# Seven kept panels instead of six: SBUF ring layout, second-pass schedule, half block at the end and start-up loads reworked

A Trainium2 kernel in raw Bass, reviewed for correctness before it was run.

## The reference

~~~python
import numpy as np
import jax
import jax.numpy as jnp
def _softmax(x, axis=-1):
    return jax.nn.softmax(x, axis=axis)
def _gelu(x):
    return jax.nn.gelu(x, approximate=True)
def _silu(x):
    return jax.nn.silu(x)
def _sigmoid(x):
    return jax.nn.sigmoid(x)
def _layernorm(x, axis=-1, eps=1e-05):
    m = jnp.mean(x, axis=axis, keepdims=True)
    v = jnp.var(x, axis=axis, keepdims=True)
    return (x - m) / jnp.sqrt(v + eps)
def _scatter_add(tgt, idx, src, axis=0):
    return tgt.at[idx].add(src)
def _segment_sum(src, seg, n):
    return jax.ops.segment_sum(src, seg, n)
kernel_name = 'mk_adj_resnorm_d1_adj_r2_19b1af'
def setup_inputs(seed: int=0):
    np.random.seed(seed)
    _w = jnp.asarray
    def _rec_inputs():
        import jax
        import jax.numpy as jnp
        _gk = jax.random.key(seed)
        x = 0.0001732 + 1 * jax.random.normal(jax.random.fold_in(_gk, 1), (5120, 64), jnp.float32)
        _a = jax.random.bernoulli(jax.random.fold_in(_gk, 2), 0.00078125, (5120, 5120))
        _a = jnp.logical_or(_a, jnp.swapaxes(_a, -1, -2))
        _a = jnp.logical_or(_a, jnp.eye(5120, dtype=bool))
        _af = _a.astype(jnp.float32)
        _af = _af * jax.random.uniform(jax.random.fold_in(_gk, 3), (5120, 5120), jnp.float32, 0.05, 0.02)
        adj = _af
        return (x, adj)
    x, adj = _rec_inputs()
    def _L0_gnn_setup():
        import jax, jax.numpy as jnp
        import numpy as np
        N_USERS = 2048
        N_ITEMS = 3072
        EMB = 64
        LN_EPS = 1e-05
        key = jax.random.key(seed)
        ks = jax.random.split(key, 10)
        N = N_USERS + N_ITEMS
        ego = jax.random.normal(ks[0], (N, EMB), jnp.float32)
        adj = (jax.random.uniform(ks[1], (N, N), jnp.float32) < 0.01).astype(jnp.float32) * 0.02
        xav = float(np.sqrt(6.0 / (EMB + EMB)))
        W_u = jax.random.uniform(ks[2], (EMB, EMB), jnp.float32, -xav, xav)
        W_i = jax.random.uniform(ks[3], (EMB, EMB), jnp.float32, -xav, xav)
        diag_u = jax.random.uniform(ks[4], (N_USERS,), jnp.float32, 0.99, 1.01)
        diag_i = jax.random.uniform(ks[5], (N_ITEMS,), jnp.float32, 0.99, 1.01)
        par_u = jax.random.uniform(ks[6], (2,), jnp.float32, 0.0, 0.99)
        par_i = jax.random.uniform(ks[7], (2,), jnp.float32, 0.0, 0.99)
        ln_gamma = jnp.ones((EMB,), jnp.float32)
        ln_beta = jnp.zeros((EMB,), jnp.float32)
        return {'ego_embeddings': ego, 'adj': adj, 'W_u': W_u, 'diag_u': diag_u, 'par_u': par_u, 'W_i': W_i, 'diag_i': diag_i, 'par_i': par_i, 'ln_gamma': ln_gamma, 'ln_beta': ln_beta}
    _L0_gnn_all = _L0_gnn_setup()
    _L0_gnn_in = {k: v for k, v in _L0_gnn_all.items() if k in ('W_u', 'diag_u', 'par_u', 'W_i', 'diag_i', 'par_i', 'ln_gamma', 'ln_beta')}
    del _L0_gnn_all
    return {'x': x, 'adj': adj, 'L0_gnn_W_u': _L0_gnn_in['W_u'], 'L0_gnn_diag_u': _L0_gnn_in['diag_u'], 'L0_gnn_par_u': _L0_gnn_in['par_u'], 'L0_gnn_W_i': _L0_gnn_in['W_i'], 'L0_gnn_diag_i': _L0_gnn_in['diag_i'], 'L0_gnn_par_i': _L0_gnn_in['par_i'], 'L0_gnn_ln_gamma': _L0_gnn_in['ln_gamma'], 'L0_gnn_ln_beta': _L0_gnn_in['ln_beta']}
def reference(x, adj, L0_gnn_W_u, L0_gnn_diag_u, L0_gnn_par_u, L0_gnn_W_i, L0_gnn_diag_i, L0_gnn_par_i, L0_gnn_ln_gamma, L0_gnn_ln_beta):
    import jax
    import jax.numpy as jnp
    def _L0_gnn_ref(ego_embeddings, adj, W_u, diag_u, par_u, W_i, diag_i, par_i, ln_gamma, ln_beta):
        import jax, jax.numpy as jnp
        import numpy as np
        N_USERS = 2048
        N_ITEMS = 3072
        EMB = 64
        LN_EPS = 1e-05
        nu = diag_u.shape[0]
        res = ego_embeddings
        ego_u = ego_embeddings[:nu]
        ego_i = ego_embeddings[nu:]
        u = par_u[0] * par_u[1] * (diag_u[:, None] * ego_u @ W_u) + ego_u
        i = par_i[0] * par_i[1] * (diag_i[:, None] * ego_i @ W_i) + ego_i
        e = jnp.concatenate([u, i], axis=0)
        h = adj @ (adj.T @ e)
        mu = jnp.mean(h, axis=-1, keepdims=True)
        var = jnp.var(h, axis=-1, keepdims=True)
        out = (h - mu) * jax.lax.rsqrt(var + LN_EPS) * ln_gamma + ln_beta + res
        return out
    x = _layernorm(x + _L0_gnn_ref(x, adj, L0_gnn_W_u, L0_gnn_diag_u, L0_gnn_par_u, L0_gnn_W_i, L0_gnn_diag_i, L0_gnn_par_i, L0_gnn_ln_gamma, L0_gnn_ln_beta), axis=-1)
    return x
_drawn_inputs = setup_inputs
def setup_inputs(seed=0):
    import zlib
    import numpy as np
    out = dict(_drawn_inputs(seed))
    spreads = {'L0_gnn_ln_gamma': (1.0, 0.2), 'L0_gnn_ln_beta': (0.0, 0.1)}
    factors = {'L0_gnn_diag_u': 8.0, 'L0_gnn_W_i': 6.067, 'L0_gnn_diag_i': 8.0}
    for name, (base, spread) in spreads.items():
        noise = np.random.default_rng([zlib.crc32(name.encode()), seed]).standard_normal(out[name].shape)
        drawn = base * np.exp(spread * noise) if base else spread * noise
        out[name] = jnp.asarray(drawn.astype(out[name].dtype))
    for name, factor in factors.items():
        out[name] = (out[name] * factor).astype(out[name].dtype)
    return out
~~~

## The kernel before

This version passed the check below.

~~~python
from contextlib import ExitStack
import concourse.bass as bass
from concourse import mybir
F32 = mybir.dt.float32
ALU = mybir.AluOpType
ACT = mybir.ActivationFunctionType
P = 128
Q = 32
SLABS = 4
EPS = 1e-05
def gnn_layer(nc, x, adj, weights, diags, vectors, constants, n_users, out):
    N, D = x.shape
    NT = N // P
    NU = n_users // P
    KEPT = 6
    RING = 3
    SLAB = N // SLABS
    BANKS = N // 2 // 512
    GROUPS = SLAB // P
    PIECES = 5
    PG = GROUPS // PIECES
    PC = SLAB // PIECES
    ROWS = 256
    R = ROWS // Q
    RAW = R * PC
    NBLOCKS = N // ROWS
    NB = (NT - KEPT) * P // ROWS
    TS = 4
    TW = 4 * ROWS
    TPB = ROWS // P
    assert D == 64 and NT - KEPT == 11 * RING + 1 and NB == 2 * KEPT + 5
    LOOPED = (NT - KEPT) // RING
    with ExitStack() as ctx:
        def sb(name, shape):
            return ctx.enter_context(nc.sbuf_tensor(name, shape, F32))
        def sem(name):
            return ctx.enter_context(nc.semaphore(name))
        ring = sb("ring", [P, RING * N])
        t_at = PIECES * RAW
        kt_at = t_at + TS * TW
        yt_sb = ring[:, t_at:t_at + BANKS * 512]
        kept = sb("kept", [P, KEPT * N])
        x_all = sb("x_all", [P, NT * D])
        y_sb = sb("y_sb", [P, 2 * BANKS * 4 * D])
        const_sb = sb("const_sb", [P, P + D])
        ident = const_sb[:, 0:P]
        fold_sb = const_sb[:, P:P + D]
        vec_sb = sb("vec_sb", [P, 2 * D + 4])
        gamma_sb = vec_sb[:, 0:D]
        beta_sb = vec_sb[:, D:2 * D]
        par = vec_sb[:, 2 * D:2 * D + 4]
        small = sb("small", [P, 2 * 512])
        xd = [small[:, s * P:(s + 1) * P] for s in range(3)]
        xt = [small[:, (3 + s) * P:(4 + s) * P] for s in range(3)]
        e_sb = [small[:, 6 * P + s * D:6 * P + (s + 1) * D] for s in range(3)]
        wz = sb("wz", [P, D + 3 * NT])
        w_sb = wz[:, 0:D]
        du = wz[:, D:D + NT]
        di = wz[:, D + NT:D + 2 * NT]
        cf = wz[:, D + 2 * NT:D + 3 * NT]
        z_sb = [wz[:, r * D:(r + 1) * D] for r in range(TPB)]
        z_k = sb("z_k", [P, D])
        z_sb = z_sb + [z_k[:, :]]
        ht_sb = sb("ht_sb", [P, (TPB + 1) * P])
        stat = sb("stat", [P, 40])
        par_prod = stat[:, 0:2]
        eps = stat[:, 39:40]
        ss = stat[:, 0:3]
        sd = stat[:, 3:6]
        rstd = stat[:, 6:9]
        bn = [stat[:, 9 + 6 * r:15 + 6 * r] for r in range(3)]
        mv = stat[:, 27:33]
        sd2 = stat[:, 33:36]
        rstd2 = stat[:, 36:39]
        bank = [ctx.enter_context(nc.psum_tensor(f"bank{b}", [P, 512], F32)) for b in range(8)]
        xt_ps, e_ps = bank[5], bank[6]
        h_ps = [bank[0], bank[1]]
        hk_ps = bank[2]
        kt_ps = [bank[3], bank[4]]
        hp_ps = bank[5]
        junk_ps = bank[6]
        yt_back = [bank[5], bank[6], bank[7], bank[0], bank[1]]
        const_in = sem("const_in")
        diag_in = sem("diag_in")
        x_in = sem("x_in")
        x_rest_in = sem("x_rest_in")
        panel_in = [sem(f"panel_in{s}") for s in range(RING)]
        kept_in = [sem(f"kept_in{s}") for s in range(KEPT)]
        zeroed = sem("zeroed")
        diag_t = sem("diag_t")
        factors = sem("factors")
        xd_ready = sem("xd_ready")
        xt_turned = sem("xt_turned")
        xt_ready = sem("xt_ready")
        xw_ready = sem("xw_ready")
        e_ready = sem("e_ready")
        x2_ready = sem("x2_ready")
        panel_used = sem("panel_used")
        yt_done = sem("yt_done")
        yt_out_v = sem("yt_out_v")
        yt_out_a = sem("yt_out_a")
        y_turned = sem("y_turned")
        y_out_v = sem("y_out_v")
        y_out_a = sem("y_out_a")
        raw_in = [sem(f"raw_in{q}") for q in range(PIECES)]
        t_ready = sem("t_ready")
        t_used = sem("t_used")
        ks_ready = sem("ks_ready")
        kt_turned = sem("kt_turned")
        kt_ready = sem("kt_ready")
        kt_used = sem("kt_used")
        ht_ready = sem("ht_ready")
        hp_ready = sem("hp_ready")
        ss_ready = sem("ss_ready")
        sd_ready = sem("sd_ready")
        rstd_ready = sem("rstd_ready")
        z_scaled = sem("z_scaled")
        z_ready = sem("z_ready")
        bn_ready = sem("bn_ready")
        mv_ready = sem("mv_ready")
        sd2_ready = sem("sd2_ready")
        rstd2_ready = sem("rstd2_ready")
        out_ready = sem("out_ready")
        stored = sem("stored")
        block = ctx.enter_context(nc.Block())
        adj_panels = adj.rearrange("(b p s) c -> b s p c", p=P, s=TPB)
        x_blocks = x.rearrange("(b p s) d -> p b (s d)", p=P, s=TPB)
        out_blocks = out.rearrange("(b p s) d -> p b (s d)", p=P, s=TPB)
        x_by_block = x_all[:, :].rearrange("p (b c) -> p b c", b=NBLOCKS)
        adj_slabs = adj.rearrange("(b i r) (g c) -> b g i r c", i=Q, r=R, g=SLABS)
        def moving(panel, k, half):
            return panel.rearrange("p (g k m h c) -> p k h g m c", g=SLABS, k=BANKS, m=2, h=2)[:, k, half]
        def of_slabs(ap):
            return ap.rearrange("p (g a j) -> p g a j", g=SLABS, j=Q)
        def by_slab(ap):
            return ap.rearrange("p (a g j) -> p g a j", g=SLABS, j=Q)
        def slot(s):
            return ring[:, s * N:(s + 1) * N]
        def kept_slot(s):
            return kept[:, s * N:(s + 1) * N]
        def y_of(group, u, half):
            at = ((2 * group + u) * 2 + half) * D
            return y_sb[:, at:at + D]
        def t_slot(n):
            return ring[:, t_at + (n % TS) * TW:t_at + (n % TS + 1) * TW]
        def kt_slot(n):
            return ring[:, kt_at + (n % 2) * 512:kt_at + (n % 2 + 1) * 512]
        def ks_slot(n):
            return small[:, (n % 2) * 512:(n % 2 + 1) * 512]
        def x_tile(t):
            return x_all[:, bass.ds(t * D, D)]
        def rounds(eng, visit):
            visit(0, 0, 0, False)
            visit(1, 1, None, True)
            with eng.Fori(1, KEPT) as i:
                visit(2 * i, 0, i, True)
                visit(2 * i + 1, 1, None, True)
            with eng.Fori(KEPT, NB // 2) as i:
                visit(2 * i, 0, None, True)
                visit(2 * i + 1, 1, None, True)
            visit(NB - 1, 0, None, True)
        @block.sync
        def _(sp):
            sp.dma_start(x_by_block[:, 0:2], x_blocks[:, 0:2]).then_inc(x_in, 16)
            sp.dma_start(slot(0), adj_panels[0, 0]).then_inc(panel_in[0], 16)
            sp.dma_start(slot(1), adj_panels[0, 1]).then_inc(panel_in[1], 16)
            sp.dma_start(x_by_block[:, 2:], x_blocks[:, 2:]).then_inc(x_rest_in, 16)
            sp.dma_start(slot(2), adj_panels[1, 0]).then_inc(panel_in[2], 16)
            with sp.Fori(0, (LOOPED - 1) // TPB) as i:
                for u in range(RING * TPB):
                    t = RING + u
                    sp.wait_ge(panel_used, RING * TPB * i + (t - RING + 1))
                    sp.dma_start(slot(t % RING),
                                 adj_panels[bass.ds(RING * i + t // TPB, 1), t % TPB].rearrange("b p c -> (b p) c")
                                 ).then_inc(panel_in[t % RING], 16)
            t = RING * LOOPED
            sp.wait_ge(panel_used, t - RING + 1)
            sp.dma_start(slot(0), adj_panels[t // TPB, t % TPB]).then_inc(panel_in[0], 16)
            for s in range(KEPT):
                t = NT - KEPT + s
                sp.dma_start(kept_slot(s), adj_panels[t // TPB, t % TPB]).then_inc(kept_in[s], 16)
            def load(b, parity, k, after):
                for q in range(PIECES):
                    if after:
                        sp.wait_ge(t_ready, (b - 1) * GROUPS + PG * (q + 1))
                    for g in range(SLABS):
                        dst = ring[Q * g:Q * (g + 1), q * RAW:(q + 1) * RAW]
                        src = adj_slabs[bass.ds(b, 1), g, :, :, q * PC:(q + 1) * PC]
                        sp.dma_start(dst.rearrange("i (r c) -> i r c", r=R),
                                     src.rearrange("b i r c -> (b i) r c")).then_inc(raw_in[q], 16)
            sp.wait_ge(panel_used, NT - KEPT)
            rounds(sp, load)
        @block.gpsimd
        def _(pool):
            nc.gpsimd.memset(wz[:, D:D + 2 * NT], 0.0).then_inc(zeroed, 1)
            def stage(b, parity, k, after):
                if k is None:
                    return
                if not after:
                    pool.wait_ge(yt_done, BANKS)
                panel = kept[:, bass.ds(k * N, N)].rearrange("p (g n a j) -> p n g a j", g=SLABS, n=GROUPS, j=Q)
                for n in range(GROUPS):
                    if after or n >= 2:
                        pool.wait_ge(kt_turned, k * GROUPS + n - 1)
                    nc.gpsimd.tensor_copy(by_slab(ks_slot(n)), panel[:, n]).then_inc(ks_ready, 1)
            rounds(pool, stage)
        @block.scalar
        def _(act):
            act.dma_start(ht_sb[0:NBLOCKS, 0:ROWS], diags).then_inc(diag_in, 16)
            act.dma_start(const_sb[:, :], constants).then_inc(diag_in, 16)
            act.dma_start(vec_sb[:, :], vectors.to_broadcast([P, 2 * D + 4])).then_inc(const_in, 16)
            act.dma_start(w_sb, weights).then_inc(const_in, 16)
            def turn_out(t, s, first=False):
                act.wait_ge(xt_turned, t + 1)
                if not first:
                    act.wait_ge(xw_ready, t - 2)
                nc.scalar.copy(xt[s], xt_ps[:, 0:P]).then_inc(xt_ready, 1)
            for s in range(3):
                turn_out(s, s, first=True)
            with act.Fori(1, NT // 3) as i:
                for s in range(3):
                    turn_out(3 * i + s, s)
            turn_out(NT - 1, (NT - 1) % 3)
            for k in range(3, BANKS):
                act.wait_ge(yt_done, k + 1)
                nc.scalar.copy(by_slab(yt_sb[:, k * 512:(k + 1) * 512]), of_slabs(bank[k][:, :])).then_inc(yt_out_a, 1)
            for k in (1, 3):
                act.wait_ge(y_turned, k + 1)
                nc.scalar.copy(y_sb[:, k * 512:(k + 1) * 512], yt_back[k][:, :]).then_inc(y_out_a, 1)
            def kept_out(k, n, early):
                act.wait_ge(kt_turned, k * GROUPS + n + 1)
                if not early:
                    act.wait_ge(kt_used, k * GROUPS + n - 1)
                nc.scalar.copy(kt_slot(n), kt_ps[n % 2][:, :]).then_inc(kt_ready, 1)
            def norm_copy(b, parity, tiles):
                act.wait_ge(t_used, (b + 1) * GROUPS)
                if tiles > TPB:
                    act.wait_ge(kt_used, (with_kept[0] + 1) * GROUPS)
                if not_first(b):
                    act.wait_ge(hp_ready, b)
                if tiles > TPB:
                    nc.scalar.copy(ht_sb[:, TPB * P:(TPB + 1) * P], hk_ps[:, 0:P])
                nc.scalar.copy(ht_sb[:, 0:ROWS].rearrange("p (i r) -> p r i", r=R),
                               h_ps[parity][:, 0:ROWS].rearrange("p (r i) -> p r i", r=R)).then_inc(ht_ready, 1)
            def norm_first(b, tiles):
                act.wait_ge(hp_ready, b + 1)
                if not_first(b):
                    act.wait_ge(rstd_ready, b)
                for r in range(tiles):
                    last = nc.scalar.activation(junk_ps[:, r * D:(r + 1) * D], hp_ps[:, r * D:(r + 1) * D],
                                                ACT.Square, accum_out=ss[:, r:r + 1])
                last.then_inc(ss_ready, 1)
                act.wait_ge(ss_ready, b + 1)
                nc.scalar.activation(sd[:, 0:tiles], ss[:, 0:tiles], ACT.Sqrt, bias=eps,
                                     scale=1.0 / D).then_inc(sd_ready, 1)
            def norm_second(b, tiles):
                act.wait_ge(mv_ready, b + 1)
                if not_first(b):
                    act.wait_ge(rstd2_ready, b)
                nc.scalar.activation(sd2[:, 0:tiles], mv[:, 1:2 * tiles:2], ACT.Sqrt,
                                     bias=eps).then_inc(sd2_ready, 1)
            def store(b):
                act.wait_ge(out_ready, b + 1)
                act.dma_start(out_blocks[:, bass.ds(b, 1)], x_by_block[:, bass.ds(b, 1)]).then_inc(stored, 16)
                if isinstance(b, int) and b == NB - 2:
                    act.dma_start(out_blocks[:, NB:NBLOCKS], x_by_block[:, NB:NBLOCKS]).then_inc(stored, 16)
            def evacuate(b, parity, k, after):
                prev = b - 1
                tiles = TPB + 1 if parity and with_kept[0] is not None else TPB
                if after:
                    norm_copy(prev, 1 - parity, tiles)
                for n in range(GROUPS if k is not None else 4):
                    if k is not None:
                        kept_out(k, n, early=not after and n < 2)
                    if after and n == 3:
                        norm_first(prev, tiles)
                    if after and n == (5 if k is not None else 3):
                        norm_second(prev, tiles)
                    if after and n == (8 if k is not None else 3):
                        store(prev)
                with_kept[0] = k
            with_kept = [None]
            def not_first(b):
                return not (isinstance(b, int) and b == 0)
            rounds(act, evacuate)
            norm_copy(NB - 1, 0, TPB)
            norm_first(NB - 1, TPB)
            norm_second(NB - 1, TPB)
            store(NB - 1)
            act.wait_ge(stored, 16 * (NB + 1))
        @block.vector
        def _(dve):
            nc.vector.memset(eps, EPS).then_inc(factors, 1)
            dve.wait_ge(const_in, 16 * 2)
            dve.wait_ge(zeroed, 1)
            nc.vector.tensor_tensor(par_prod, par[:, 0:4:2], par[:, 1:4:2], ALU.mult).then_inc(factors, 1)
            dve.wait_ge(factors, 2)
            nc.vector.tensor_copy(cf[:, 0:NU], par_prod[:, 0:1].to_broadcast([P, NU]))
            nc.vector.tensor_copy(cf[:, NU:NT], par_prod[:, 1:2].to_broadcast([P, NT - NU]))
            dve.wait_ge(diag_t, 1)
            diag_ps = xt_ps[:, 0:NT].rearrange("p (s b) -> p b s", s=TPB)
            nc.vector.tensor_copy(du[:, 0:NU].rearrange("p (b s) -> p b s", s=TPB), diag_ps[:, 0:NU // TPB])
            nc.vector.tensor_copy(di[:, NU:NT].rearrange("p (b s) -> p b s", s=TPB),
                                  diag_ps[:, NU // TPB:]).then_inc(factors, 1)
            dve.wait_ge(factors, 3)
            dve.wait_ge(x_in, 16)
            def embed(t, s, first=False):
                if not first:
                    dve.wait_ge(xt_turned, t - 2)
                nc.vector.tensor_scalar(xd[s][:, 0:D], x_tile(t), du[:, bass.ds(t, 1)], None, ALU.mult)
                nc.vector.tensor_scalar(xd[s][:, D:2 * D], x_tile(t), di[:, bass.ds(t, 1)], None,
                                        ALU.mult).then_inc(xd_ready, 1)
                dve.wait_ge(xw_ready, t + 1)
                if not first:
                    dve.wait_ge(panel_used, t - 2)
                nc.vector.scalar_tensor_tensor(out=e_sb[s], in0=e_ps[:, 0:D], scalar=cf[:, bass.ds(t, 1)],
                                               in1=x_tile(t), op0=ALU.mult, op1=ALU.add).then_inc(e_ready, 1)
                dve.wait_ge(e_ready, t + 1)
                nc.vector.scalar_tensor_tensor(out=x_tile(t), in0=x_tile(t), scalar=2.0, in1=beta_sb,
                                               op0=ALU.mult, op1=ALU.add).then_inc(x2_ready, 1)
            for s in range(3):
                embed(s, s, first=True)
            dve.wait_ge(x_rest_in, 16)
            with dve.Fori(1, NT // 3) as i:
                for s in range(3):
                    embed(3 * i + s, s)
            embed(NT - 1, (NT - 1) % 3)
            for k in range(3):
                dve.wait_ge(yt_done, k + 1)
                nc.vector.tensor_copy(by_slab(yt_sb[:, k * 512:(k + 1) * 512]), of_slabs(bank[k][:, :])).then_inc(yt_out_v, 1)
            for k in (0, 2, 4):
                dve.wait_ge(y_turned, k + 1)
                nc.vector.tensor_copy(y_sb[:, k * 512:(k + 1) * 512], yt_back[k][:, :]).then_inc(y_out_v, 1)
            def norm_first(b, tiles):
                dve.wait_ge(sd_ready, b + 1)
                nc.vector.reciprocal(rstd[:, 0:tiles], sd[:, 0:tiles]).then_inc(rstd_ready, 1)
                dve.wait_ge(rstd_ready, b + 1)
                for r in range(tiles):
                    last = nc.vector.scalar_tensor_tensor(
                        out=z_sb[r], in0=hp_ps[:, r * D:(r + 1) * D], scalar=rstd[:, r:r + 1],
                        in1=gamma_sb, op0=ALU.mult, op1=ALU.mult)
                last.then_inc(z_scaled, 1)
                dve.wait_ge(z_scaled, b + 1)
                for r in range(tiles):
                    last = nc.vector.tensor_tensor(z_sb[r], z_sb[r], x_tile(tile_of(b, r)), ALU.add)
                last.then_inc(z_ready, 1)
                dve.wait_ge(z_ready, b + 1)
                for r in range(tiles):
                    last = nc.vector.bn_stats(bn[r], z_sb[r])
                last.then_inc(bn_ready, 1)
            def norm_mean(tiles):
                for r in range(tiles):
                    last = nc.vector.bn_aggr(mv[:, 2 * r:2 * r + 2], bn[r])
                last.then_inc(mv_ready, 1)
            def norm_second(b, tiles):
                dve.wait_ge(sd2_ready, b + 1)
                nc.vector.reciprocal(rstd2[:, 0:tiles], sd2[:, 0:tiles]).then_inc(rstd2_ready, 1)
                dve.wait_ge(rstd2_ready, b + 1)
                for r in range(tiles):
                    last = nc.vector.tensor_scalar(x_tile(tile_of(b, r)), z_sb[r], mv[:, 2 * r:2 * r + 1],
                                                   rstd2[:, r:r + 1], ALU.subtract, ALU.mult)
                last.then_inc(out_ready, 1)
            with_kept = [None]
            def tile_of(b, r):
                return TPB * b + r if r < TPB else NT - KEPT + with_kept[0]
            def turn(b, parity, k, after):
                tiles = TPB + 1 if parity and with_kept[0] is not None else TPB
                for q in range(PIECES):
                    dve.wait_ge(raw_in[q], 16 * SLABS * (b + 1))
                    raw = ring[:, q * RAW:(q + 1) * RAW].rearrange("p (r w a c) -> p w a r c", r=R, w=PG, c=Q)
                    for w in range(PG):
                        n = q * PG + w
                        if after or n >= TS:
                            dve.wait_ge(t_used, b * GROUPS + n - TS + 1)
                        if after and n == 8:
                            dve.wait_ge(bn_ready, b)
                        nc.vector.transpose(t_slot(parity * GROUPS + n).rearrange("p (a r c) -> p a r c", a=4, r=R),
                                            raw[:, w]).then_inc(t_ready, 1)
                        if after and n == 7:
                            norm_first(b - 1, tiles)
                        if after and n == 8:
                            norm_mean(tiles)
                        if after and n == 9:
                            norm_second(b - 1, tiles)
                with_kept[0] = k
            dve.wait_ge(y_turned, BANKS)
            rounds(dve, turn)
            norm_first(NB - 1, TPB)
            dve.wait_ge(bn_ready, NB)
            norm_mean(TPB)
            norm_second(NB - 1, TPB)
        @block.tensor
        def _(pe):
            pe.wait_ge(diag_in, 32)
            for s in range(TPB):
                tr = pe.transpose(xt_ps[:, s * NBLOCKS:(s + 1) * NBLOCKS], ht_sb[0:NBLOCKS, s:ROWS:TPB],
                                  ident[0:NBLOCKS, 0:NBLOCKS])
            tr.then_inc(diag_t, 1)
            def turn_x(t, s):
                pe.wait_ge(xd_ready, t + 1)
                if not (isinstance(t, int) and t == 0):
                    pe.wait_ge(xt_ready, t)
                pe.transpose(xt_ps[:, 0:P], xd[s], ident).then_inc(xt_turned, 1)
            def embed(t, s):
                pe.wait_ge(xt_ready, t + 1)
                if not (isinstance(t, int) and t == 0):
                    pe.wait_ge(e_ready, t)
                pe.matmul(e_ps[:, 0:D], xt[s], w_sb, start=True, stop=True).then_inc(xw_ready, 1)
            def multiply(t, panel, s, first=False, last=False):
                pe.wait_ge(e_ready, t + 1)
                for k in range(BANKS):
                    for half in range(2):
                        mm = pe.matmul(bank[k][D * half:D * (half + 1), :], e_sb[s], moving(panel, k, half),
                                       start=first, stop=last)
                    if last:
                        mm.then_inc(yt_done, 1)
                    if k == 1 and not last:
                        turn_x(t + 1, (s + 1) % 3)
                    if k == 3 and not last:
                        embed(t + 1, (s + 1) % 3)
                if not last:
                    mm.then_inc(panel_used, 1)
            turn_x(0, 0)
            embed(0, 0)
            for s in range(RING):
                pe.wait_ge(panel_in[s], 16)
                multiply(s, slot(s), s, first=(s == 0))
            with pe.Fori(1, LOOPED) as i:
                for s in range(RING):
                    pe.wait_ge(panel_in[s], 16 * (i + 1))
                    multiply(RING * i + s, slot(s), s)
            pe.wait_ge(panel_in[0], 16 * (LOOPED + 1))
            multiply(NT - KEPT - 1, slot(0), 0)
            for s in range(KEPT):
                t = NT - KEPT + s
                pe.wait_ge(kept_in[s], 16)
                multiply(t, kept_slot(s), t % 3, last=(s == KEPT - 1))
            for k in range(BANKS):
                if k < 3:
                    pe.wait_ge(yt_out_v, k + 1)
                else:
                    pe.wait_ge(yt_out_a, k - 2)
                for a in range(4):
                    tr = pe.transpose(yt_back[k][:, a * P:(a + 1) * P], yt_sb[:, (4 * k + a) * P:(4 * k + a + 1) * P], ident)
                tr.then_inc(y_turned, 1)
            def group(b, parity, n):
                pe.wait_ge(t_ready, b * GROUPS + n + 1)
                t = t_slot(parity * GROUPS + n)
                for u in range(2):
                    for half in range(2):
                        at = (2 * half + u) * ROWS
                        mm = pe.matmul(h_ps[parity][D * half:D * (half + 1), 0:ROWS], y_of(n, u, half),
                                       t[:, at:at + ROWS], start=(n == 0 and u == 0),
                                       stop=(n == GROUPS - 1 and u == 1))
                return mm
            def kept_turn(k, n, early):
                pe.wait_ge(ks_ready, k * GROUPS + n + 1)
                if not early:
                    pe.wait_ge(kt_ready, k * GROUPS + n - 1)
                ks = ks_slot(n)
                for a in range(4):
                    tr = pe.transpose(kt_ps[n % 2][:, a * P:(a + 1) * P], ks[:, a * P:(a + 1) * P], ident)
                tr.then_inc(kt_turned, 1)
            def kept_group(k, n):
                pe.wait_ge(kt_ready, k * GROUPS + n + 1)
                for u in range(2):
                    for half in range(2):
                        at = (2 * half + u) * P
                        mm = pe.matmul(hk_ps[D * half:D * (half + 1), 0:P], y_of(n, u, half),
                                       kt_slot(n)[:, at:at + P], start=(n == 0 and u == 0),
                                       stop=(n == GROUPS - 1 and u == 1))
                mm.then_inc(kt_used, 1)
            def norm_fold(b, tiles):
                pe.wait_ge(ht_ready, b + 1)
                if not (isinstance(b, int) and b == 0):
                    pe.wait_ge(z_scaled, b)
                for r in range(tiles):
                    rows = slice(r, ROWS, TPB) if r < TPB else slice(ROWS, ROWS + P)
                    mm = pe.matmul(hp_ps[:, r * D:(r + 1) * D], ht_sb[:, rows], fold_sb,
                                   start=True, stop=True)
                mm.then_inc(hp_ready, 1)
            with_kept = [None]
            def product(b, parity, k, after):
                tiles = TPB + 1 if parity and with_kept[0] is not None else TPB
                if not (isinstance(b, int) and b < 2):
                    pe.wait_ge(ht_ready, b - 1)
                for n in range(GROUPS):
                    mm = group(b, parity, n)
                    mm.then_inc(t_used, 1)
                    if k is not None:
                        kept_turn(k, n, early=not after and n < 2)
                        if n >= 1:
                            kept_group(k, n - 1)
                    if parity and n == 0 and with_kept[0] is not None:
                        kept_group(with_kept[0], GROUPS - 1)
                    if after and n == 2:
                        norm_fold(b - 1, tiles)
                with_kept[0] = k
            pe.wait_ge(y_out_v, 3)
            pe.wait_ge(y_out_a, 2)
            rounds(pe, product)
            norm_fold(NB - 1, TPB)
_INS = ['x', 'adj', 'L0_gnn_W_u', 'L0_gnn_diag_u', 'L0_gnn_par_u', 'L0_gnn_W_i', 'L0_gnn_diag_i',
        'L0_gnn_par_i', 'L0_gnn_ln_gamma', 'L0_gnn_ln_beta']
def kernel(**inputs):
    import numpy as _np
    import concourse.bacc as _bacc
    from concourse import mybir as _mybir
    from concourse.bass_utils import run_bass_kernel_spmd as _run
    nc = _bacc.Bacc("TRN2", target_bir_lowering=False, num_devices=1, dynamic_dma_scratch_size=2048)
    d = {name.removeprefix('L0_gnn_'): _np.asarray(inputs[name]) for name in _INS}
    features = d['x'].shape[1]
    given = {
        'x': d['x'], 'adj': d['adj'],
        'weights': _np.concatenate([d['W_u'], d['W_i']]),
        'diags': _np.concatenate([d['diag_u'], d['diag_i']]).reshape(-1, 256),
        'vectors': _np.concatenate([d['ln_gamma'], d['ln_beta'], d['par_u'], d['par_i']])[None],
        'constants': _np.concatenate([_np.eye(128, dtype=_np.float32),
                                      _np.tile(_np.eye(features, dtype=_np.float32) - _np.float32(1.0 / features),
                                               (2, 1))], axis=1),
    }
    arrays, args = {}, []
    for name, a in given.items():
        a = _np.ascontiguousarray(a)
        arrays[f"in_{name}_dram"] = a
        args.append(nc.dram_tensor(f"in_{name}_dram", a.shape, _mybir.dt.from_np(a.dtype), kind="ExternalInput").ap())
    args.append(d['diag_u'].shape[0])
    args.append(nc.dram_tensor("out_0_dram", d['x'].shape, _mybir.dt.float32, kind="ExternalOutput").ap())
    gnn_layer(nc, *args)
    r = _run(nc, [arrays], core_ids=[0])
    return r.results[0]["out_0_dram"]
~~~

## The change

The change keeps one more 128-row panel of `adj` in SBUF, so the second product re-reads less from DRAM. To make room, `y_sb` moves into the tail of `ring` and the transposed slots drop from four to two. Each kept panel is now worked off over two row blocks, five column groups per block, and is normalised with the odd block that follows. The 33 streamed row tiles become sixteen full blocks plus a half block that takes every second row, and the vector and weight loads move to the sync queue with a semaphore each.

~~~diff
--- before.py
+++ after.py
@@ -11,38 +11,40 @@
 def gnn_layer(nc, x, adj, weights, diags, vectors, constants, n_users, out):
     N, D = x.shape
     NT = N // P
     NU = n_users // P
-    KEPT = 6
+    KEPT = 7
     RING = 3
     SLAB = N // SLABS
     BANKS = N // 2 // 512
     GROUPS = SLAB // P
-    PIECES = 5
-    PG = GROUPS // PIECES
-    PC = SLAB // PIECES
+    PIECES = (4, 4, 2)
+    ENDS = (4, 8, 10)
     ROWS = 256
     R = ROWS // Q
-    RAW = R * PC
+    KG = GROUPS // 2
     NBLOCKS = N // ROWS
-    NB = (NT - KEPT) * P // ROWS
-    TS = 4
+    TPB = ROWS // P
+    NB = (NT - KEPT) // TPB
+    TS = 2
     TW = 4 * ROWS
-    TPB = ROWS // P
-    assert D == 64 and NT - KEPT == 11 * RING + 1 and NB == 2 * KEPT + 5
+    assert D == 64 and NT - KEPT == 11 * RING == TPB * NB + 1 and NB == 2 * KEPT + 2
     LOOPED = (NT - KEPT) // RING
     with ExitStack() as ctx:
         def sb(name, shape):
             return ctx.enter_context(nc.sbuf_tensor(name, shape, F32))
         def sem(name):
             return ctx.enter_context(nc.semaphore(name))
-        ring = sb("ring", [P, RING * N])
-        t_at = PIECES * RAW
+        t_at = R * SLAB
         kt_at = t_at + TS * TW
+        y_at = kt_at + 2 * 512
+        y_width = 2 * BANKS * 4 * D
+        ring = sb("ring", [P, y_at + y_width])
         yt_sb = ring[:, t_at:t_at + BANKS * 512]
+        y_sb = ring[:, y_at:y_at + y_width]
+        assert RING * N <= y_at + y_width and BANKS * 512 <= y_at - t_at
         kept = sb("kept", [P, KEPT * N])
         x_all = sb("x_all", [P, NT * D])
-        y_sb = sb("y_sb", [P, 2 * BANKS * 4 * D])
         const_sb = sb("const_sb", [P, P + D])
         ident = const_sb[:, 0:P]
         fold_sb = const_sb[:, P:P + D]
         vec_sb = sb("vec_sb", [P, 2 * D + 4])
@@ -79,9 +81,10 @@
         kt_ps = [bank[3], bank[4]]
         hp_ps = bank[5]
         junk_ps = bank[6]
         yt_back = [bank[5], bank[6], bank[7], bank[0], bank[1]]
-        const_in = sem("const_in")
+        vec_in = sem("vec_in")
+        w_in = sem("w_in")
         diag_in = sem("diag_in")
         x_in = sem("x_in")
         x_rest_in = sem("x_rest_in")
         panel_in = [sem(f"panel_in{s}") for s in range(RING)]
@@ -101,9 +104,9 @@
         yt_out_a = sem("yt_out_a")
         y_turned = sem("y_turned")
         y_out_v = sem("y_out_v")
         y_out_a = sem("y_out_a")
-        raw_in = [sem(f"raw_in{q}") for q in range(PIECES)]
+        raw_in = [sem(f"raw_in{q}") for q in range(len(PIECES))]
         t_ready = sem("t_ready")
         t_used = sem("t_used")
         ks_ready = sem("ks_ready")
         kt_turned = sem("kt_turned")
@@ -148,21 +151,29 @@
         def ks_slot(n):
             return small[:, (n % 2) * 512:(n % 2 + 1) * 512]
         def x_tile(t):
             return x_all[:, bass.ds(t * D, D)]
+        def raw_piece(q, r_steps):
+            at = R * P * (ENDS[q] - PIECES[q])
+            return ring[:, at:at + r_steps * P * PIECES[q]]
         def rounds(eng, visit):
-            visit(0, 0, 0, False)
-            visit(1, 1, None, True)
+            visit(0, 0, R, 0, None)
+            visit(1, 1, R, 0, None)
             with eng.Fori(1, KEPT) as i:
-                visit(2 * i, 0, i, True)
-                visit(2 * i + 1, 1, None, True)
-            with eng.Fori(KEPT, NB // 2) as i:
-                visit(2 * i, 0, None, True)
-                visit(2 * i + 1, 1, None, True)
-            visit(NB - 1, 0, None, True)
+                visit(2 * i, 0, R, i, i - 1)
+                visit(2 * i + 1, 1, R, i, None)
+            visit(NB - 2, 0, R, None, KEPT - 1)
+            visit(NB - 1, 1, R, None, None)
+            visit(NB, 0, R // TPB, None, None)
+        def tiles_of(done):
+            return TPB if done is None else TPB + 1
+        def is_at(b, value):
+            return isinstance(b, int) and b == value
         @block.sync
         def _(sp):
             sp.dma_start(x_by_block[:, 0:2], x_blocks[:, 0:2]).then_inc(x_in, 16)
+            sp.dma_start(vec_sb[:, :], vectors.to_broadcast([P, 2 * D + 4])).then_inc(vec_in, 16)
+            sp.dma_start(w_sb, weights).then_inc(w_in, 16)
             sp.dma_start(slot(0), adj_panels[0, 0]).then_inc(panel_in[0], 16)
             sp.dma_start(slot(1), adj_panels[0, 1]).then_inc(panel_in[1], 16)
             sp.dma_start(x_by_block[:, 2:], x_blocks[:, 2:]).then_inc(x_rest_in, 16)
             sp.dma_start(slot(2), adj_panels[1, 0]).then_inc(panel_in[2], 16)
@@ -172,45 +183,40 @@
                     sp.wait_ge(panel_used, RING * TPB * i + (t - RING + 1))
                     sp.dma_start(slot(t % RING),
                                  adj_panels[bass.ds(RING * i + t // TPB, 1), t % TPB].rearrange("b p c -> (b p) c")
                                  ).then_inc(panel_in[t % RING], 16)
-            t = RING * LOOPED
-            sp.wait_ge(panel_used, t - RING + 1)
-            sp.dma_start(slot(0), adj_panels[t // TPB, t % TPB]).then_inc(panel_in[0], 16)
             for s in range(KEPT):
                 t = NT - KEPT + s
                 sp.dma_start(kept_slot(s), adj_panels[t // TPB, t % TPB]).then_inc(kept_in[s], 16)
-            def load(b, parity, k, after):
-                for q in range(PIECES):
-                    if after:
-                        sp.wait_ge(t_ready, (b - 1) * GROUPS + PG * (q + 1))
+            def load(b, parity, r_steps, k, done):
+                step = R // r_steps
+                for q, groups in enumerate(PIECES):
+                    if not is_at(b, 0):
+                        sp.wait_ge(t_ready, (b - 1) * GROUPS + ENDS[q])
+                    cols = slice(P * (ENDS[q] - groups), P * ENDS[q])
                     for g in range(SLABS):
-                        dst = ring[Q * g:Q * (g + 1), q * RAW:(q + 1) * RAW]
-                        src = adj_slabs[bass.ds(b, 1), g, :, :, q * PC:(q + 1) * PC]
-                        sp.dma_start(dst.rearrange("i (r c) -> i r c", r=R),
-                                     src.rearrange("b i r c -> (b i) r c")).then_inc(raw_in[q], 16)
+                        dst = raw_piece(q, r_steps)[Q * g:Q * (g + 1)].rearrange("i (r c) -> i r c", r=r_steps)
+                        src = adj_slabs[bass.ds(b, 1), g, :, 0:R:step, cols]
+                        sp.dma_start(dst, src.rearrange("b i r c -> (b i) r c")).then_inc(raw_in[q], 16)
             sp.wait_ge(panel_used, NT - KEPT)
             rounds(sp, load)
         @block.gpsimd
         def _(pool):
             nc.gpsimd.memset(wz[:, D:D + 2 * NT], 0.0).then_inc(zeroed, 1)
-            def stage(b, parity, k, after):
+            def stage(b, parity, r_steps, k, done):
                 if k is None:
                     return
-                if not after:
-                    pool.wait_ge(yt_done, BANKS)
                 panel = kept[:, bass.ds(k * N, N)].rearrange("p (g n a j) -> p n g a j", g=SLABS, n=GROUPS, j=Q)
-                for n in range(GROUPS):
-                    if after or n >= 2:
+                for n in range(parity * KG, (parity + 1) * KG):
+                    if not (is_at(b, 0) and n < 2):
                         pool.wait_ge(kt_turned, k * GROUPS + n - 1)
                     nc.gpsimd.tensor_copy(by_slab(ks_slot(n)), panel[:, n]).then_inc(ks_ready, 1)
+            pool.wait_ge(yt_done, BANKS)
             rounds(pool, stage)
         @block.scalar
         def _(act):
             act.dma_start(ht_sb[0:NBLOCKS, 0:ROWS], diags).then_inc(diag_in, 16)
             act.dma_start(const_sb[:, :], constants).then_inc(diag_in, 16)
-            act.dma_start(vec_sb[:, :], vectors.to_broadcast([P, 2 * D + 4])).then_inc(const_in, 16)
-            act.dma_start(w_sb, weights).then_inc(const_in, 16)
             def turn_out(t, s, first=False):
                 act.wait_ge(xt_turned, t + 1)
                 if not first:
                     act.wait_ge(xw_ready, t - 2)
@@ -231,21 +237,22 @@
                 act.wait_ge(kt_turned, k * GROUPS + n + 1)
                 if not early:
                     act.wait_ge(kt_used, k * GROUPS + n - 1)
                 nc.scalar.copy(kt_slot(n), kt_ps[n % 2][:, :]).then_inc(kt_ready, 1)
-            def norm_copy(b, parity, tiles):
+            def norm_copy(b, parity, r_steps, done):
                 act.wait_ge(t_used, (b + 1) * GROUPS)
-                if tiles > TPB:
-                    act.wait_ge(kt_used, (with_kept[0] + 1) * GROUPS)
-                if not_first(b):
+                if done is not None:
+                    act.wait_ge(kt_used, (done + 1) * GROUPS)
+                if not is_at(b, 0):
                     act.wait_ge(hp_ready, b)
-                if tiles > TPB:
-                    nc.scalar.copy(ht_sb[:, TPB * P:(TPB + 1) * P], hk_ps[:, 0:P])
-                nc.scalar.copy(ht_sb[:, 0:ROWS].rearrange("p (i r) -> p r i", r=R),
-                               h_ps[parity][:, 0:ROWS].rearrange("p (r i) -> p r i", r=R)).then_inc(ht_ready, 1)
+                if done is not None:
+                    nc.scalar.copy(ht_sb[:, ROWS:ROWS + P], hk_ps[:, 0:P])
+                rows = r_steps * Q
+                nc.scalar.copy(ht_sb[:, 0:rows].rearrange("p (i r) -> p r i", r=r_steps),
+                               h_ps[parity][:, 0:rows].rearrange("p (r i) -> p r i", r=r_steps)).then_inc(ht_ready, 1)
             def norm_first(b, tiles):
                 act.wait_ge(hp_ready, b + 1)
-                if not_first(b):
+                if not is_at(b, 0):
                     act.wait_ge(rstd_ready, b)
                 for r in range(tiles):
                     last = nc.scalar.activation(junk_ps[:, r * D:(r + 1) * D], hp_ps[:, r * D:(r + 1) * D],
                                                 ACT.Square, accum_out=ss[:, r:r + 1])
@@ -254,45 +261,41 @@
                 nc.scalar.activation(sd[:, 0:tiles], ss[:, 0:tiles], ACT.Sqrt, bias=eps,
                                      scale=1.0 / D).then_inc(sd_ready, 1)
             def norm_second(b, tiles):
                 act.wait_ge(mv_ready, b + 1)
-                if not_first(b):
+                if not is_at(b, 0):
                     act.wait_ge(rstd2_ready, b)
                 nc.scalar.activation(sd2[:, 0:tiles], mv[:, 1:2 * tiles:2], ACT.Sqrt,
                                      bias=eps).then_inc(sd2_ready, 1)
             def store(b):
                 act.wait_ge(out_ready, b + 1)
                 act.dma_start(out_blocks[:, bass.ds(b, 1)], x_by_block[:, bass.ds(b, 1)]).then_inc(stored, 16)
-                if isinstance(b, int) and b == NB - 2:
-                    act.dma_start(out_blocks[:, NB:NBLOCKS], x_by_block[:, NB:NBLOCKS]).then_inc(stored, 16)
-            def evacuate(b, parity, k, after):
-                prev = b - 1
-                tiles = TPB + 1 if parity and with_kept[0] is not None else TPB
+                if is_at(b, NB - 2):
+                    act.dma_start(out_blocks[:, NB + 1:], x_by_block[:, NB + 1:]).then_inc(stored, 16)
+            def evacuate(b, parity, r_steps, k, done):
+                after = not is_at(b, 0)
                 if after:
-                    norm_copy(prev, 1 - parity, tiles)
-                for n in range(GROUPS if k is not None else 4):
+                    norm_copy(b - 1, 1 - parity, R, done)
+                for step in range(KG):
+                    if after and step == 2:
+                        norm_first(b - 1, tiles_of(done))
+                    if after and step == 3:
+                        norm_second(b - 1, tiles_of(done))
+                    if after and step == 4:
+                        store(b - 1)
                     if k is not None:
+                        n = parity * KG + step
                         kept_out(k, n, early=not after and n < 2)
-                    if after and n == 3:
-                        norm_first(prev, tiles)
-                    if after and n == (5 if k is not None else 3):
-                        norm_second(prev, tiles)
-                    if after and n == (8 if k is not None else 3):
-                        store(prev)
-                with_kept[0] = k
-            with_kept = [None]
-            def not_first(b):
-                return not (isinstance(b, int) and b == 0)
             rounds(act, evacuate)
-            norm_copy(NB - 1, 0, TPB)
-            norm_first(NB - 1, TPB)
-            norm_second(NB - 1, TPB)
-            store(NB - 1)
-            act.wait_ge(stored, 16 * (NB + 1))
+            norm_copy(NB, 0, R // TPB, None)
+            norm_first(NB, 1)
+            norm_second(NB, 1)
+            store(NB)
+            act.wait_ge(stored, 16 * (NB + 2))
         @block.vector
         def _(dve):
             nc.vector.memset(eps, EPS).then_inc(factors, 1)
-            dve.wait_ge(const_in, 16 * 2)
+            dve.wait_ge(vec_in, 16)
             dve.wait_ge(zeroed, 1)
             nc.vector.tensor_tensor(par_prod, par[:, 0:4:2], par[:, 1:4:2], ALU.mult).then_inc(factors, 1)
             dve.wait_ge(factors, 2)
             nc.vector.tensor_copy(cf[:, 0:NU], par_prod[:, 0:1].to_broadcast([P, NU]))
@@ -330,9 +333,9 @@
                 nc.vector.tensor_copy(by_slab(yt_sb[:, k * 512:(k + 1) * 512]), of_slabs(bank[k][:, :])).then_inc(yt_out_v, 1)
             for k in (0, 2, 4):
                 dve.wait_ge(y_turned, k + 1)
                 nc.vector.tensor_copy(y_sb[:, k * 512:(k + 1) * 512], yt_back[k][:, :]).then_inc(y_out_v, 1)
-            def norm_first(b, tiles):
+            def norm_first(b, tiles, done):
                 dve.wait_ge(sd_ready, b + 1)
                 nc.vector.reciprocal(rstd[:, 0:tiles], sd[:, 0:tiles]).then_inc(rstd_ready, 1)
                 dve.wait_ge(rstd_ready, b + 1)
                 for r in range(tiles):
@@ -341,9 +344,9 @@
                         in1=gamma_sb, op0=ALU.mult, op1=ALU.mult)
                 last.then_inc(z_scaled, 1)
                 dve.wait_ge(z_scaled, b + 1)
                 for r in range(tiles):
-                    last = nc.vector.tensor_tensor(z_sb[r], z_sb[r], x_tile(tile_of(b, r)), ALU.add)
+                    last = nc.vector.tensor_tensor(z_sb[r], z_sb[r], x_tile(tile_of(b, r, done)), ALU.add)
                 last.then_inc(z_ready, 1)
                 dve.wait_ge(z_ready, b + 1)
                 for r in range(tiles):
                     last = nc.vector.bn_stats(bn[r], z_sb[r])
@@ -351,45 +354,44 @@
             def norm_mean(tiles):
                 for r in range(tiles):
                     last = nc.vector.bn_aggr(mv[:, 2 * r:2 * r + 2], bn[r])
                 last.then_inc(mv_ready, 1)
-            def norm_second(b, tiles):
+            def norm_second(b, tiles, done):
                 dve.wait_ge(sd2_ready, b + 1)
                 nc.vector.reciprocal(rstd2[:, 0:tiles], sd2[:, 0:tiles]).then_inc(rstd2_ready, 1)
                 dve.wait_ge(rstd2_ready, b + 1)
                 for r in range(tiles):
-                    last = nc.vector.tensor_scalar(x_tile(tile_of(b, r)), z_sb[r], mv[:, 2 * r:2 * r + 1],
+                    last = nc.vector.tensor_scalar(x_tile(tile_of(b, r, done)), z_sb[r], mv[:, 2 * r:2 * r + 1],
                                                    rstd2[:, r:r + 1], ALU.subtract, ALU.mult)
                 last.then_inc(out_ready, 1)
-            with_kept = [None]
-            def tile_of(b, r):
-                return TPB * b + r if r < TPB else NT - KEPT + with_kept[0]
-            def turn(b, parity, k, after):
-                tiles = TPB + 1 if parity and with_kept[0] is not None else TPB
-                for q in range(PIECES):
+            def tile_of(b, r, done):
+                return TPB * b + r if r < TPB else NT - KEPT + done
+            def turn(b, parity, r_steps, k, done):
+                first, mean, second = (6, 8, 9) if k is not None else (4, 5, 7)
+                for q, groups in enumerate(PIECES):
                     dve.wait_ge(raw_in[q], 16 * SLABS * (b + 1))
-                    raw = ring[:, q * RAW:(q + 1) * RAW].rearrange("p (r w a c) -> p w a r c", r=R, w=PG, c=Q)
-                    for w in range(PG):
-                        n = q * PG + w
-                        if after or n >= TS:
+                    raw = raw_piece(q, r_steps).rearrange("p (r w a c) -> p w a r c", r=r_steps, w=groups, c=Q)
+                    for w in range(groups):
+                        n = ENDS[q] - groups + w
+                        if not (is_at(b, 0) and n < TS):
                             dve.wait_ge(t_used, b * GROUPS + n - TS + 1)
-                        if after and n == 8:
+                        if not is_at(b, 0) and n == mean:
                             dve.wait_ge(bn_ready, b)
-                        nc.vector.transpose(t_slot(parity * GROUPS + n).rearrange("p (a r c) -> p a r c", a=4, r=R),
-                                            raw[:, w]).then_inc(t_ready, 1)
-                        if after and n == 7:
-                            norm_first(b - 1, tiles)
-                        if after and n == 8:
-                            norm_mean(tiles)
-                        if after and n == 9:
-                            norm_second(b - 1, tiles)
-                with_kept[0] = k
+                        turned = t_slot(n)[:, 0:r_steps * P].rearrange("p (a r c) -> p a r c", a=4, r=r_steps)
+                        nc.vector.transpose(turned, raw[:, w]).then_inc(t_ready, 1)
+                        if not is_at(b, 0):
+                            if n == first:
+                                norm_first(b - 1, tiles_of(done), done)
+                            if n == mean:
+                                norm_mean(tiles_of(done))
+                            if n == second:
+                                norm_second(b - 1, tiles_of(done), done)
             dve.wait_ge(y_turned, BANKS)
             rounds(dve, turn)
-            norm_first(NB - 1, TPB)
-            dve.wait_ge(bn_ready, NB)
-            norm_mean(TPB)
-            norm_second(NB - 1, TPB)
+            norm_first(NB, 1, None)
+            dve.wait_ge(bn_ready, NB + 1)
+            norm_mean(1)
+            norm_second(NB, 1, None)
         @block.tensor
         def _(pe):
             pe.wait_ge(diag_in, 32)
             for s in range(TPB):
@@ -420,18 +422,17 @@
                         embed(t + 1, (s + 1) % 3)
                 if not last:
                     mm.then_inc(panel_used, 1)
             turn_x(0, 0)
+            pe.wait_ge(w_in, 16)
             embed(0, 0)
             for s in range(RING):
                 pe.wait_ge(panel_in[s], 16)
                 multiply(s, slot(s), s, first=(s == 0))
             with pe.Fori(1, LOOPED) as i:
                 for s in range(RING):
                     pe.wait_ge(panel_in[s], 16 * (i + 1))
                     multiply(RING * i + s, slot(s), s)
-            pe.wait_ge(panel_in[0], 16 * (LOOPED + 1))
-            multiply(NT - KEPT - 1, slot(0), 0)
             for s in range(KEPT):
                 t = NT - KEPT + s
                 pe.wait_ge(kept_in[s], 16)
                 multiply(t, kept_slot(s), t % 3, last=(s == KEPT - 1))
@@ -442,18 +443,18 @@
                     pe.wait_ge(yt_out_a, k - 2)
                 for a in range(4):
                     tr = pe.transpose(yt_back[k][:, a * P:(a + 1) * P], yt_sb[:, (4 * k + a) * P:(4 * k + a + 1) * P], ident)
                 tr.then_inc(y_turned, 1)
-            def group(b, parity, n):
+            def group(b, parity, r_steps, n):
                 pe.wait_ge(t_ready, b * GROUPS + n + 1)
-                t = t_slot(parity * GROUPS + n)
+                rows = r_steps * Q
                 for u in range(2):
                     for half in range(2):
-                        at = (2 * half + u) * ROWS
-                        mm = pe.matmul(h_ps[parity][D * half:D * (half + 1), 0:ROWS], y_of(n, u, half),
-                                       t[:, at:at + ROWS], start=(n == 0 and u == 0),
+                        at = (2 * half + u) * rows
+                        mm = pe.matmul(h_ps[parity][D * half:D * (half + 1), 0:rows], y_of(n, u, half),
+                                       t_slot(n)[:, at:at + rows], start=(n == 0 and u == 0),
                                        stop=(n == GROUPS - 1 and u == 1))
-                return mm
+                mm.then_inc(t_used, 1)
             def kept_turn(k, n, early):
                 pe.wait_ge(ks_ready, k * GROUPS + n + 1)
                 if not early:
                     pe.wait_ge(kt_ready, k * GROUPS + n - 1)
@@ -462,45 +463,46 @@
                     tr = pe.transpose(kt_ps[n % 2][:, a * P:(a + 1) * P], ks[:, a * P:(a + 1) * P], ident)
                 tr.then_inc(kt_turned, 1)
             def kept_group(k, n):
                 pe.wait_ge(kt_ready, k * GROUPS + n + 1)
+                if n == 0 and not is_at(k, 0):
+                    pe.wait_ge(ht_ready, 2 * k)
                 for u in range(2):
                     for half in range(2):
                         at = (2 * half + u) * P
                         mm = pe.matmul(hk_ps[D * half:D * (half + 1), 0:P], y_of(n, u, half),
                                        kt_slot(n)[:, at:at + P], start=(n == 0 and u == 0),
                                        stop=(n == GROUPS - 1 and u == 1))
                 mm.then_inc(kt_used, 1)
-            def norm_fold(b, tiles):
+            def norm_fold(b, r_steps, done):
                 pe.wait_ge(ht_ready, b + 1)
-                if not (isinstance(b, int) and b == 0):
+                if not is_at(b, 0):
                     pe.wait_ge(z_scaled, b)
-                for r in range(tiles):
-                    rows = slice(r, ROWS, TPB) if r < TPB else slice(ROWS, ROWS + P)
-                    mm = pe.matmul(hp_ps[:, r * D:(r + 1) * D], ht_sb[:, rows], fold_sb,
-                                   start=True, stop=True)
+                step = r_steps * Q // P
+                tiles = [slice(r, r_steps * Q, step) for r in range(step)]
+                if done is not None:
+                    tiles.append(slice(ROWS, ROWS + P))
+                for r, rows in enumerate(tiles):
+                    mm = pe.matmul(hp_ps[:, r * D:(r + 1) * D], ht_sb[:, rows], fold_sb, start=True, stop=True)
                 mm.then_inc(hp_ready, 1)
-            with_kept = [None]
-            def product(b, parity, k, after):
-                tiles = TPB + 1 if parity and with_kept[0] is not None else TPB
+            def product(b, parity, r_steps, k, done):
                 if not (isinstance(b, int) and b < 2):
                     pe.wait_ge(ht_ready, b - 1)
                 for n in range(GROUPS):
-                    mm = group(b, parity, n)
-                    mm.then_inc(t_used, 1)
-                    if k is not None:
-                        kept_turn(k, n, early=not after and n < 2)
-                        if n >= 1:
-                            kept_group(k, n - 1)
-                    if parity and n == 0 and with_kept[0] is not None:
-                        kept_group(with_kept[0], GROUPS - 1)
-                    if after and n == 2:
-                        norm_fold(b - 1, tiles)
-                with_kept[0] = k
+                    group(b, parity, r_steps, n)
+                    if n == 0 and done is not None:
+                        kept_group(done, GROUPS - 1)
+                    if n % 2 and k is not None:
+                        kn = parity * KG + n // 2
+                        kept_turn(k, kn, early=(is_at(k, 0) and kn < 2))
+                        if kn > 0:
+                            kept_group(k, kn - 1)
+                    if n == 2 and not is_at(b, 0):
+                        norm_fold(b - 1, R, done)
             pe.wait_ge(y_out_v, 3)
             pe.wait_ge(y_out_a, 2)
             rounds(pe, product)
-            norm_fold(NB - 1, TPB)
+            norm_fold(NB, R // TPB, None)
 _INS = ['x', 'adj', 'L0_gnn_W_u', 'L0_gnn_diag_u', 'L0_gnn_par_u', 'L0_gnn_W_i', 'L0_gnn_diag_i',
         'L0_gnn_par_i', 'L0_gnn_ln_gamma', 'L0_gnn_ln_beta']
 def kernel(**inputs):
     import numpy as _np
~~~

## The check

The check is the build for the chip, then a run in the instruction-level simulator with its race detector on. The run must end, and the outputs must be finite and agree with the reference within bounds. The ways it can end:

A. it passes
B. a data race: two accesses to the same memory (SBUF, PSUM or DRAM) that nothing orders, a PSUM bank conflict among them
C. a semaphore race: a wait that different increments can meet, or an increment or clear that is not ordered with a wait and can change what the wait sees
D. deadlock or hang: instructions wait on each other for ever, whether the build finds the cycle, the simulator stops, or the run times out
E. NaN or inf turns up in an output or on the way
F. wrong values: finite, but they differ from the reference by more than the check allows
G. a read of memory that was never written or still holds another tile's data, or an access out of bounds
H. the build refuses the kernel: no space, an operand or instruction that the hardware rules do not allow, or a check of the builder such as low-precision accumulation
I. the chip stops the program with an error

## The review, before the run

**Sizes.** `NT - KEPT` = 33 = 11·3 = 2·16+1 and `NB` = 16 = 2·7+2, so the assert holds. `t_at` = 10240, `kt_at` = 12288, `y_at` = 13312, and the ring is 15872 words wide against `RING * N` = 15360. The tensors sum to about 225,170 bytes per partition: ring 63,488, kept 143,360, `x_all` 10,240, the rest about 8,080. The Trainium skill page on SBUF gives 224 KiB active per partition. If `dynamic_dma_scratch_size=2048` is the whole carve-out, 227,328 remain. This fits with about 2 KiB spare, and it deserves the least trust because the old version used only about 212,880.

**Overlaps in `ring`.**
- Raw pieces fill 0..10240, which is slots 0 and 1. `sp.wait_ge(panel_used, NT - KEPT)` covers every ring panel.
- `yt_sb` (10240..12800) and `y_sb` (13312..15872) lie in or past slot 2. Both are written only after `yt_done` or `y_turned`, so after PE has read panel 32.
- The t slots overwrite `yt_sb` after `dve.wait_ge(y_turned, BANKS)`. `kt_slot` is written after `kt_turned`, which PE signals later still.

**First pass.** Panels: 3 + 5·6 = 33 ring loads, eleven per slot, and PE waits up to 16·11. Kept tiles 33..39 use `t % 3`, in step with `e_sb`. `w_in` is awaited before `embed(0, 0)`; `vec_in` is awaited by DVE, the only reader of `vec_sb`.

**Raw loads.** Each visit adds 4·16 = 64 to `raw_in[q]`, and DVE waits for `16 * SLABS * (b + 1)`. The reload waits for `t_ready` at `(b - 1) * GROUPS + ENDS[q]`, so the piece has been read and the next increments cannot meet the old wait.

**t slots.** With TS = 2, the wait `b * GROUPS + n - TS + 1` is exactly the use two groups earlier. Ten groups per block is even, so `n % 2` stays aligned.

**Kept pipeline.** Visit 2k does groups 0..4, visit 2k+1 does 5..9, and `kept_group(done, GROUPS - 1)` follows in visit 2k+2 at n = 0.
- `ks_slot`: the pool waits for `kt_turned` at 10k+n-1. `kt_ps`: PE waits for `kt_ready` at 10k+n-1. `kt_slot`: ACT waits for `kt_used` at 10k+n-1. Each is the use two steps back.
- `hk_ps` is read in `norm_copy(2k-1)` after `kt_used` reaches 10k. Its next accumulation waits `ht_ready >= 2k`, which that copy produces. Bank 2 has no other user then, so no `start` clears a live sum.

**Deadlock, visit with k.** PE reaches n = 2 and folds once ACT has copied. ACT does two kept copies (PE n = 1, 3) and then `norm_first`. DVE needs that after transpose 6, which needs only group 4. `mv_ready` comes after transpose 8, which needs group 6. ACT then does `norm_second` and `kept_out` of step 3, which PE needs at n = 9. DVE's `norm_second` follows transpose 9, ACT stores, then makes the fifth copy, needed only in the next visit. No cycle. In visit 14, `kept_group(6, 9)` runs at n = 0, before the fold at n = 2.

**Norm buffers.** `h_ps[parity]` is guarded by `ht_ready >= b-1`, `ht_sb` by `hp_ready`, `hp_ps` by `z_scaled`, and `sd`/`sd2` by `rstd_ready`/`rstd2_ready`. `bn_ready` is awaited before each `norm_mean`, and the final wait is NB+1 = 17 for 17 visits.

**Half block.** Rows with r = 0, 2, 4, 6 are 8i+2r' = 2(4i+r'), so p = 4i+r', which is tile 32. `ht_sb` column i·4+r' is p, and `norm_fold` uses `slice(0, 128, 1)`. `mv[:, 1:2:2]` has one element.

**Stores.** Tile 33 shares block 16 with tile 32 and is finished in visit 2. Blocks 17..19 leave with `store(14)`, after tile 39 was finished with block 13. There are 17 + 1 stores and the wait is 16·18.

**Numerics and uninitialised reads.** The arithmetic is unchanged. The last visit reads only the 512 t-slot columns and 128 PSUM columns that it writes.

A 86%, B 3%, C 1%, D 3%, E 0.5%, F 2%, G 1%, H 3%, I 0.5%

Forecast: A

## The result

The version passed the check.

## Why

The pass agrees with the counts below; no variant with a wait removed is shown, so every "would have broken" is traced from the code and not run.

**Space.** The tensors add up to 225,168 bytes per partition; with y as a separate 10,240-byte tensor the ring would still need 61,440 bytes, and the sum would be 233,360. `ring = sb("ring", [P, y_at + y_width])` puts y behind the t and kt slots and saves 8,192. A separate `y_sb` would exceed 224 KiB (229,376) and not fit at all.

**Ring sharing.** `yt_sb` is words 10240..12800 and `y_sb` starts at 13312. Copies into `y_sb` start after the first `y_turned`, while later columns of `yt_sb` may still be waiting for their transpose. The assert `BANKS * 512 <= y_at - t_at` keeps them apart. Had `y_at` been set to `kt_at`, that assert would have failed; without it, nothing would order the first y copy after PE's reads of the last 512 words of `yt_sb`. The t slots wait for `dve.wait_ge(y_turned, BANKS)`.

**Raw pieces.** Each of the seventeen visits adds 64 to `raw_in[q]`. The reload waits for `(b - 1) * GROUPS + ENDS[q]`, a cumulative count. With `PIECES[q]` in place of `ENDS[q]`, piece 1 would be reloaded after four transposes instead of eight, a race with DVE.

**Two t slots.** Both the skip `n < TS` and the wait `b * GROUPS + n - TS + 1` use TS, so halving the slots tightened the wait too. Ten groups per visit is even, so `n % 2` carries over visits.

**Kept sums in bank 2.** For k of 1 or more, `kept_group(k, 0)` runs in visit 2k at n = 3. Before it, at n = 2, PE runs `norm_fold(b - 1, R, done)`, whose `pe.wait_ge(ht_ready, b + 1)` asks for 2k. The wait `pe.wait_ge(ht_ready, 2 * k)` asks for the same count, so it is a second guard. That `ht_ready` increment sits on the ACT copy after the `hk_ps` copy, in one in-order engine queue. The old sum is therefore out before the `start` matmuls begin the new sum in the bank.

**Deferred last group.** `kept_group(done, GROUPS - 1)` runs at n = 0 of visit 2k+2 and brings `kt_used` to 10(k+1), which `norm_copy` waits for. Leaving it out in visit 14 would stop `kt_used` at 69 against a wait for 70, and ACT would hang.

**Interleaving on ACT.** `norm_second` stands before `kept_out` of step 3. PE passes group 7 before it needs the copy of step 2, so `t_used` reaches the count that transpose 8 needs. With `norm_second` before the copy of step 1, PE would stop at n = 5 with six groups of the visit done. DVE needs seven before transpose 8 and `norm_mean`, and ACT waits for `mv_ready`: a cycle.

**Half block.** Rows 0, 2, 4, 6 of each eight are tile 32 in order, and `step` is 1 in `norm_fold`. Tile 33 in the same block was finished in visit 2, so `store(NB)` sends both. Stores number 18, against `16 * (NB + 2)`.

The bare pass does not show how much slack any wait has, nor the exact scratch size that the build reserved.

## On a chip

The tensors take 225,168 bytes per partition, more than the roughly 208 KiB that the Trainium skill's page on SBUF calls usable after a 16 KiB descriptor scratch; the old version's 212,880 stayed just below that. The code asks for `dynamic_dma_scratch_size=2048` and starts no DMA from the GpSimd queue, which by that page is what the scratch serves, but nothing shown confirms that a run on a chip accepts the smaller reserve. Timing is also open.

## The review in hindsight

The forecast was right. The deciding steps were the ring layout, the sum of the tensors, about 2 KiB under the limit it assumed, and the walk through one visit with a kept panel, where PE, ACT and DVE each wait on the other two. It named SBUF space as the place of least trust and put numbers on it.

One passage is looser than the code. On `hk_ps` it says "Its next accumulation waits `ht_ready >= 2k`, which that copy produces". The `hk_ps` copy carries no increment; the next copy on ACT does, and the order of the two on one engine closes the gap. It also rests the case on that wait, while the fold at n = 2 of the same visit has already waited for the same count. Neither changes the conclusion.

It also used 224 KiB less 2 KiB as the limit, on the stated condition that the requested scratch is the whole carve-out, without noting that the skill page's 208 KiB figure was met before and is now passed.

## What to carry to other kernels

When a change buys space by laying one buffer over another, list each word range with its first write and last read, and check that the write waits on a semaphore raised after that read. When a slot count or piece size changes, check that both the wait and the start-up exception come from the same constant, and that reload waits are cumulative. When work is spread over more loop trips, count the deferred last step into every trip that follows, the one after the loop included, and walk one trip of all engines together for a cycle.
